# A change to a kernel

A Trainium2 kernel in raw Bass. Each change is traced through the code before it is run; then its result is given, and at the end why.

## The inputs

From the reference program:

~~~python
kernel_name = 'mk_adj_preln_d4_adj_r2_29eb0b'
~~~

The reference program's inputs, by name, type and shape:

~~~text
x: float32 [16, 512, 128]
adj: float32 [512, 512]
L0_gnn_Wg0: float32 [128, 128]
L0_gnn_bg0: float32 [128]
L0_gnn_Wg1: float32 [128, 128]
L0_gnn_bg1: float32 [128]
L0_gnn_Wih: float32 [4, 512, 128]
L0_gnn_Whh: float32 [4, 512, 128]
L0_gnn_bih: float32 [4, 512]
L0_gnn_bhh: float32 [4, 512]
L1_gnn_W: float32 [128, 128]
L1_gnn_a: float32 [256, 1]
L2_gnn_W1: float32 [256, 128]
L2_gnn_b1: float32 [256]
L2_gnn_g1: float32 [256]
L2_gnn_be1: float32 [256]
L2_gnn_W2: float32 [128, 256]
L2_gnn_b2: float32 [128]
L2_gnn_g2: float32 [128]
L2_gnn_be2: float32 [128]
L3_gnn_Wqkv: float32 [128, 384]
L3_gnn_Wo: float32 [128, 128]
~~~

## The kernel

This version passes the check below. Parts that the changes do not touch are left out, as marked.

~~~python
from contextlib import ExitStack
import concourse.bass as bass
from concourse import mybir
F32 = mybir.dt.float32
F32R = mybir.dt.float32r
ALU = mybir.AluOpType
ACT = mybir.ActivationFunctionType
P = 128
NB, T, D = 16, 512, 128
CH = T // P
SKIP = 4
HALVES = 2
MIX = 4
EPS = 1e-5
NEG = -1e30
SLOPE = 0.2
VECS = [("bih", 16), ("bg0", 1), ("b1", 2), ("g1", 2), ("be1", 2), ("b2", 1), ("g2", 1), ("be2", 1), ("a", 2)]
COL, _at = {}, 0
for _name, _n in VECS:
    COL[_name] = _at
    _at += _n
NVEC = _at
BHH_COL = 32
class Step:
    def __init__(self, j, slot, i=None, unroll=0):
        self.j, self.slot, self.i, self.unroll = j, slot, i, unroll
    def has(self, lag):
        return not isinstance(self.j, int) or 0 <= self.j - lag < NB
    def b(self, lag):
        return self.j - lag
    def ring(self, lag, n):
        return (self.slot - lag) % n
    def group(self, lag):
        at = (self.slot - lag) // MIX
        return at if self.i is None else self.i * (self.unroll // MIX) + at
    def member(self, lag):
        return (self.slot - lag) % MIX
    def from_(self, lag, n):
        return not isinstance(self.j, int) or self.j - lag >= n
def pipeline(eng, start, unroll, lags, step, between=lambda j: None, first=0):
    for j in range(first, start):
        step(Step(j, j))
        between(j)
    with eng.Fori(0, (NB - start) // unroll) as i:
        for k in range(unroll):
            step(Step(i * unroll + (start + k), start + k, i, unroll))
    for j in range(NB, NB + lags):
        step(Step(j, j))
        between(j)
def program(nc, x, adj, Wg0, bg0, Wg1, bg1, Wih, Whh, bih, bhh, gat_W, gat_a,
            W1, b1, g1, be1, W2, b2, g2, be2, Wqkv, Wo, out):
    ctx = ExitStack()
    with ctx:
        def sb(name, shape, dt=F32):
            return ctx.enter_context(nc.sbuf_tensor(name, shape, dt))
        def sem(name):
            return ctx.enter_context(nc.semaphore(name))
        bank = [ctx.enter_context(nc.psum_tensor(f"bank{i}", [P, 512], F32)) for i in range(8)]
        X = sb("x_stream", [P, NB, CH, D])
        A = sb("adj_rows", [P, CH, T])
        Ath = sb("adjT_hi", [P, CH, T], F32R)
        Atl = sb("adjT_lo", [P, CH, T], F32R)
        with nc.sbuf_tensor("col_hi", [P, NB, T], F32R) as Ch, nc.sbuf_tensor("col_lo", [P, NB, T], F32R) as Cl:
            pass
        ZK = sb("z_kept", [P, HALVES, NB, T])
# ... lines 66 to 69 left out
        V = sb("vec_cols", [P, 48])
# ... lines 71 to 111 left out
        SR = sb("scratch_r", [P, 8192], F32R)
        SF = sb("scratch_f", [P, 9728])
        Chm, Clm = (t.rearrange("p (n e) t -> p n (e t)", e=MIX).rearrange("p n (t e) -> p n t e", e=MIX)
                    for t in (Ch, Cl))
        def mixed(t, st, lag):
            return t[:, bass.ds(st.group(lag), 1), :, st.member(lag)].rearrange("p o t -> p (o t)")
# ... lines 118 to 137 left out
        N = carve(SF, 0, 4, CH, D)
# ... lines 139 to 155 left out
        TG = carve(SF, 0, 2, 4, T)
        CC = carve(SF, 4096, 2, T)
        TC = carve(SF, 5120, 2, T)
        HF = carve(SF, 6144, 2, T)
        TA = carve(SF, 7168, T)
        TB = carve(SF, 7680, T)
        HT = carve(SF, 9216, T)
        AG = carve(SF, 2560, T)
        U = carve(SF, 3072, 2, CH, T)
        PT = carve(SF, 7168, CH, T)
        NT = carve(SF, 2048, T)
# ... lines 167 to 169 left out
        RZ = carve(SF, 2048, 2, HALVES, T)
# ... lines 171 to 188 left out
        def apart(dve):
            pads.append(len(pads) % 32)
            dve.memset(pad[0:1, pads[-1]:pads[-1] + 1], 0.0)
        def ln_stats(dve, st, lag, nth):
            b, r = st.b(lag), st.ring(lag, 2)
            n = nth * NB + b
            if nth or st.from_(lag, 2):
                dve.wait_ge(ln_sums, n - 1)
            apart(dve)
            for c in range(CH):
                i = dve.bn_stats(stats[:, r, c, :], X[:, bass.ds(b, 1), c, :].rearrange("p o d -> p (o d)"))
            i.then_inc(ln_stats_done, 1)
# ... lines 201 to 224 left out
        def ln_apply(act, st, lag, nth, ring):
            b, r = st.b(lag), st.ring(lag, 2)
            n = nth * NB + b
            act.wait_ge(ln_scale_ready, n + 1)
            for c in range(CH):
                i = act.activation(N[:, st.ring(lag, ring), c, :],
                                   X[:, bass.ds(b, 1), c, :].rearrange("p o d -> p (o d)"),
                                   ACT.Relu, bias=nbias[:, r, c:c + 1], scale=rstd[:, r, c:c + 1])
            i.then_inc(ln_normed, 1)
        def product(pe, o, w, xv, first=True, last=True):
            pe.matmul(o, w[0], xv[0], start=first, stop=False)
            pe.matmul(o, w[0], xv[1], start=False, stop=False)
            return pe.matmul(o, w[1], xv[0], start=False, stop=last)
        def colb(t, b):
            return t[:, bass.ds(b, 1), :].rearrange("p o t -> p (o t)")
        def z_kept(h, b):
            return colb(ZK[:, h], b)
        def o_kept(b):
            return colb(ZK[:, 0], b)
# ... lines 244 to 249 left out
        ahat_tmp = sem("ahat_tmp")
        gate_mm = sem("gate_mm")
        cell_gates = sem("cell_gates")
        all_gates = sem("all_gates")
        cell_parts = sem("cell_parts")
        cell_new = sem("cell_new")
        cell_tanh = sem("cell_tanh")
        h_full, h_hi, h_split = sem("h_full"), sem("h_hi"), sem("h_split")
        def attention_events(name, events):
            return {k: sem(f"{name}_{k}") for k in events.split()}
        gat = attention_events("gat", "col t1 x_new t2 nt proj s1 s1_8 u e_top l_top bias relu v exp pt_mm pt_dve "
                               "pt_act ag_mm ag out_mm rden final")
        att = attention_events("att", "col t1 x_new t2 nt_hi nt w_hi w_split proj qt_hi qt sc u bias exp pt_mm "
                               "pt_dve pt_act ag_mm ag out_mm rden final")
        l2_hi, l2_split = sem("l2_h_hi"), sem("l2_h_split")
        l2_agg, l2_agg_hi, l2_agg_split = sem("l2_agg"), sem("l2_agg_hi"), sem("l2_agg_split")
        l2_z, l2_zkept, l2_zstats = sem("l2_z"), sem("l2_z_kept"), sem("l2_z_stats")
        bn_var, bn_rs, bn_ready = sem("bn_var"), sem("bn_rs"), sem("bn_ready")
        l2_relu = sem("l2_relu")
        l2_o, l2_o_stats, l2_kept = sem("l2_o"), sem("l2_o_stats"), sem("l2_o_kept")
        causal_ready, mask_ready = sem("causal_ready"), sem("mask_ready")
        out_dma = sem("out_dma")
        block = ctx.enter_context(nc.Block())
        GATES = (0, 2, 1, 3)
        def lstm_units(p):
            nb = {1: 1, 2: 2, 3: 2, 4: 4}[p]
            return nb, T // p, NB // (2 * nb)
        SUB, GAT0 = {1: 0}, {1: 0}
        for _p in range(1, SKIP + 1):
            _r = lstm_units(_p)[2]
            SUB[_p + 1] = SUB[_p] + _r * _p * 2
            GAT0[_p + 1] = GAT0[_p] + _r * 2 * (4 * _p - 1)
        def col_view(t, p, r, k, s):
            nb, nw, _ = lstm_units(p)
            n = nw * nb // MIX
            if p == 1:
                return t.rearrange("q g t e -> q (g t e)")[:, bass.ds(r * (2 * T) + k * T, T)]
            at, group = (0, r * 2 + k) if nb == MIX else (k * n, r)
            v = t[:, bass.ds(group, 1), at * p:(at + n) * p, :]
            return v.rearrange("q o (w s) e -> q (o w) s e", s=p)[:, :, s, :]
        def tile_view(v, p):
            nb, nw, _ = lstm_units(p)
            v = v[:, 0:nb * nw]
            return v if p == 1 else v.rearrange("q (w e) -> q w e", e=MIX)
        def lstm_loop(eng, body):
            for p in range(1, SKIP + 1):
                R_ = lstm_units(p)[2]
                after = (p + 1, 0) if 1 < p < SKIP else None
                body(p, 0, (p, 1) if p > 1 else None)
                if R_ > 2:
                    with eng.Fori(1, R_ - 1) as r:
                        body(p, r, (p, r + 1) if p > 1 else None)
                body(p, R_ - 1, after)
        def begun(p, r):
            return p > 2 or (p == 2 and not (isinstance(r, int) and r == 0))
        GROUPS = [("adj", 0), ("adj", 1), ("adj", 2), ("adj", 3), ("vec", 0), ("bg1", 0), ("rowsum", 0),
                  ("colsum", 0), ("diag", 0), ("deg", 0), ("tw", 0), ("dinv", 0), ("bnw", 0), ("fold", 0),
                  ("wih", 0), ("wih", 1), ("wih", 2), ("wih", 3), ("whh", 0), ("whh", 1), ("whh", 2),
                  ("ahat", 0), ("ahat", 1), ("ahat", 2), ("ahat", 3)]
        BANKS = [3, 4, 5, 6, 7, 7, 7] + [7] * 7 + [0, 1, 2, 3] + [1, 5, 7] + [4, 5, 6, 7]
        BEFORE_GCN, INPUT_WEIGHTS, STATE_WEIGHTS, A_HAT = range(0, 4), range(14, 18), range(18, 21), range(21, 25)
        WITH_GCN = {2: range(4, 7), 3: range(7, 8), 4: range(8, 9), 5: range(9, 11), 7: range(11, 14),
                    NB + 3: INPUT_WEIGHTS}
        L2_EARLY = {NB: range(0, 1), NB + 1: range(1, 2), NB + 2: range(2, 4), NB + 3: range(4, 6)}
        @block.sync
        def _(sp):
            xv = x.rearrange("b (c p) d -> p b c d", p=P)
            sp.dma_start(X[:, 0, :, :], xv[:, 0, :, :]).then_inc(in_x0, 16)
            sp.dma_start(A[:, :, :], adj.rearrange("(c p) s -> p c s", p=P)).then_inc(in_adj, 16)
            sp.dma_start(gcn_w32[:, 0, :], Wg0).then_inc(in_gcn_w, 16)
            sp.dma_start(gcn_w32[:, 1, :], Wg1).then_inc(in_gcn_w, 16)
            for q in range(4):
                for b in range(max(4 * q, 1), 4 * q + 4):
                    sp.dma_start(X[:, b, :, :], xv[:, b, :, :]).then_inc(in_x[q], 16)
                if q == 0:
                    r = 0
                    for ap, n in ((bih.rearrange("l (g d) -> (l g) d", d=P), 16), (bg0.rearrange("(o d) -> o d", o=1), 1),
                                  (b1.rearrange("(o d) -> o d", o=2), 2), (g1.rearrange("(o d) -> o d", o=2), 2),
                                  (be1.rearrange("(o d) -> o d", o=2), 2), (b2.rearrange("(o d) -> o d", o=1), 1),
                                  (g2.rearrange("(o d) -> o d", o=1), 1), (be2.rearrange("(o d) -> o d", o=1), 1),
                                  (gat_a.rearrange("(k o) u -> k (o u)", k=2), 2)):
                        sp.dma_start(vec_rows[r:r + n, :], ap).then_inc(in_vec, 16)
                        r += n
                    sp.dma_start(bhh_rows[0:16, :], bhh.rearrange("l (g d) -> (l g) d", d=P)).then_inc(in_vec, 16)
                    sp.dma_start(bg1_row[:, :], bg1.rearrange("(o d) -> o d", o=1)).then_inc(in_vec, 16)
                if q == 0:
                    sp.dma_start(gat_w[:, :], gat_W).then_inc(in_small, 16)
                    sp.dma_start(wo32[:, :], Wo).then_inc(in_small, 16)
                    sp.dma_start(stage_w[:, 0, :], gat_W).then_inc(in_small, 16)
                    sp.dma_start(stage_w[:, 4:6, :], W1.rearrange("(h p) d -> p h d", p=P)).then_inc(in_small, 16)
                    sp.dma_start(stage_w[:, 6:8, :], W2.rearrange("o (h d) -> o h d", h=2)).then_inc(in_small, 16)
                    sp.dma_start(stage_w[:, 1:4, :], Wqkv.rearrange("c (k d) -> c k d", k=3)).then_inc(in_small, 16)
            sp.dma_start(wih_rows[:, :, :], Wih.rearrange("l (g p) d -> p (l g) d", p=P)).then_inc(in_lstm, 16)
            sp.dma_start(whh_rows[:, :, :], Whh[1:SKIP].rearrange("l (g p) d -> p (l g) d", p=P)).then_inc(in_lstm, 16)
            sp.wait_ge(gat["final"], NB)
            sp.dma_start(A[:, :, :], adj.rearrange("(c p) s -> p c s", p=P)).then_inc(in_adj2, 16)
            ov = out.rearrange("b (c p) d -> p b c d", p=P)
            with sp.Fori(0, NB) as b:
                sp.wait_ge(att["final"], b + 1)
                sp.dma_start(ov[:, bass.ds(b, 1), :, :], X[:, bass.ds(b, 1), :, :]).then_inc(out_dma, 16)
            sp.wait_ge(out_dma, 16 * NB)
        @block.gpsimd
        def _(pool):
            pool.memset(ones[:, :], 1.0).then_inc(consts, 1)
            pool.memset(neg_half[:, :], -0.5).then_inc(consts, 1)
            pool.memset(d_eps[:, :], D * EPS).then_inc(consts, 1)
            pool.memset(quarter_d[:, :], D / 4).then_inc(consts, 1)
            pool.memset(sqrt_d[:, :], float(D) ** 0.5).then_inc(consts, 1)
            pool.wait_ge(consts, 1)
            pool.affine_select(out=ident[:, :], in_=ones[:, :], compare_op=ALU.is_equal, fill=0.0, base=0,
                               pattern=[[-1, P]], channel_multiplier=1).then_inc(consts, 1)
            pool.wait_ge(consts, 6)
            def gcn_step(st):
                if st.has(0):
                    ln_scale(pool, st, 0, 0)
            def gcn_between(j):
                if j == 5:
                    pool.wait_ge(deg_ready, 1)
                    pool.tensor_tensor(dinv[:, :], deg[:, :], neg_half[:, :], ALU.pow).then_inc(dinv_ready, 1)
            pipeline(pool, 8, 2, 0, gcn_step, gcn_between)
            def gat_step(st):
                if st.has(0):
                    b = st.b(0)
                    if isinstance(b, int) and b == 1:
                        pool.wait_ge(h_split, SUB[SKIP + 1])
                    if st.from_(0, 1):
                        pool.wait_ge(gat["t1"], b)
                    pool.tensor_tensor(HT, mixed(Chm, st, 0).bitcast(F32), mixed(Clm, st, 0).bitcast(F32),
                                       ALU.add).then_inc(gat["col"], 1)
                if st.has(1):
                    ln_scale(pool, st, 1, 1)
            pool.wait_ge(h_split, SUB[SKIP] + 2 * SKIP)
            pipeline(pool, 4, 4, 1, gat_step)
            pipeline(pool, 2, 2, 0, lambda st: ln_scale(pool, st, 0, 2))
            pool.wait_ge(bn_var, 1)
            pool.tensor_tensor(brs[:, 0:2], bve[:, 0:2], neg_half[:, 0:2], ALU.pow).then_inc(bn_rs, 1)
            pool.wait_ge(in_adj2, 16)
            for c in range(CH):
                blk = A[:, c, c * P:(c + 1) * P]
                pool.affine_select(out=blk, in_=blk, compare_op=ALU.is_ge, fill=NEG, base=0,
                                   pattern=[[-1, P]], channel_multiplier=1).then_inc(causal_ready, 1)
            pool.wait_ge(bn_var, 2)
            pool.tensor_tensor(brs[:, 2:3], bve[:, 2:3], neg_half[:, 0:1], ALU.pow).then_inc(bn_rs, 1)
            pipeline(pool, 2, 2, 0, lambda st: ln_scale(pool, st, 0, 3))
        @block.tensor
        def _(pe):
            pe.wait_ge(consts, 6)
            def transposes4(bk, srcs):
                for i, s in enumerate(srcs):
                    mm = pe.transpose(bank[bk][:, i * P:(i + 1) * P], s, ident[:, :])
                return mm
            def prepare(groups):
                for g in groups:
                    kind, c = GROUPS[g]
                    bk = bank[BANKS[g]]
                    if 4 <= g < INPUT_WEIGHTS[0] or g in A_HAT:
                        pe.wait_ge(prep_done, g if BANKS[g - 1] == BANKS[g] else g - c)
                    if g in INPUT_WEIGHTS and c == 3:
                        pe.wait_ge(gcn_z_sum, NB)
                    if g == STATE_WEIGHTS[0]:
                        pe.wait_ge(prep_done, INPUT_WEIGHTS[1] + 1)
                    if kind == "vec":
                        pe.wait_ge(in_vec, 16 * 11)
                        pe.transpose(bk[:, 0:NVEC], vec_rows[0:NVEC, :], ident[0:NVEC, 0:NVEC])
                        mm = pe.transpose(bk[:, BHH_COL:BHH_COL + 16], bhh_rows[0:16, :], ident[0:16, 0:16])
                    elif kind == "adj":
                        if c == 0:
                            pe.wait_ge(in_adj, 16)
                        mm = transposes4(BANKS[g], [A[:, t, c * P:(c + 1) * P] for t in range(CH)])
                    elif kind == "rowsum":
                        for c in range(CH):
                            pe.matmul(bk[:, :], ones_r[:, :], Ath[:, c, :], start=(c == 0), stop=False)
                            mm = pe.matmul(bk[:, :], ones_r[:, :], Atl[:, c, :], start=False, stop=(c == CH - 1))
                    elif kind == "colsum":
                        for c in range(CH):
                            mm = pe.matmul(bk[:, :], ones[:, :], A[:, c, :], start=(c == 0), stop=(c == CH - 1))
                    elif kind == "diag":
                        pe.wait_ge(diag_ready, 1)
                        mm = pe.matmul(bk[:, :], ones[:, :], diag_blocks.rearrange("p a b -> p (a b)"),
                                       start=True, stop=True)
                    elif kind == "bg1":
                        mm = pe.matmul(bk[:, 0:P], ones[0:1, :], bg1_row[:, :], start=True, stop=True)
                    elif kind == "tw":
                        pe.wait_ge(in_small, 16 * 6)
                        mm = transposes4(BANKS[g], [stage_w[:, i, :] for i in range(4)])
                    elif kind == "bnw":
                        mm = transposes4(BANKS[g], [stage_w[:, i, :] for i in range(4, 8)])
                    elif kind == "fold":
                        pe.matmul(bk[:, 0:2], tw[:, 0, :], V[:, COL["a"]:COL["a"] + 2], start=True, stop=True)
                        pe.matmul(bk[:, P:2 * P], tw[:, 1, :], tw[:, 2, :], start=True, stop=True)
                        mm = pe.matmul(bk[:, 2 * P:3 * P], tw[:, 3, :], wo32[:, :], start=True, stop=True)
                    elif kind == "deg":
                        mm = transposes4(BANKS[g], [deg_rows[:, c * P:(c + 1) * P] for c in range(CH)])
                    elif kind == "dinv":
                        pe.wait_ge(dinv_col, 1)
                        mm = transposes4(BANKS[g], [dinv_cols[:, c * P:(c + 1) * P] for c in range(CH)])
                    elif kind == "ahat":
                        pe.wait_ge(diag_ready, 2)
                        mm = transposes4(BANKS[g], [loops[:, c, :] if t == c else A[:, t, c * P:(c + 1) * P]
                                                    for t in range(CH)])
                    elif kind == "wih":
                        pe.wait_ge(in_lstm, 32)
                        mm = transposes4(BANKS[g], [wih_rows[:, 4 * c + k, :] for k in range(4)])
                    else:
                        mm = transposes4(BANKS[g], [whh_rows[:, 4 * c + k, :] for k in range(4)])
                    mm.then_inc(prep_mm, 1)
            prepare(BEFORE_GCN)
            pe.wait_ge(prep_done, CH)
            def gcn_step(st):
                if st.has(2):
                    b, r = st.b(2), st.ring(2, 2)
                    pe.wait_ge(gcn_h, b + 1)
                    if st.from_(2, 2):
                        pe.wait_ge(gcn_agg_split, b - 1)
                    for c in range(CH):
                        mm = product(pe, bank[r][:, :], (Hh[:, r, c, :], Hl[:, r, c, :]), (Ath[:, c, :], Atl[:, c, :]),
                                     c == 0, c == CH - 1)
                    mm.then_inc(gcn_agg, 1)
                if st.has(3):
                    b, r = st.b(3), st.ring(3, 2)
                    pe.wait_ge(gcn_agg_split, b + 1)
                    if st.from_(3, 2):
                        pe.wait_ge(gcn_z_sum, b - 1)
                    product(pe, bank[2 + r][:, :], (gcn_wh[:, 0, :], gcn_wl[:, 0, :]),
                            (Gh[:, r, :], Gl[:, r, :])).then_inc(gcn_z, 1)
                if st.has(4):
                    b, r = st.b(4), st.ring(4, 2)
                    pe.wait_ge(gcn_z_split, b + 1)
                    if st.from_(4, 2):
                        pe.wait_ge(gcn_y_sum, b - 1)
                    for c in range(CH):
                        cs = slice(c * P, (c + 1) * P)
                        mm = product(pe, bank[4 + r][:, cs], (Zh[:, r, cs], Zl[:, r, cs]),
                                     (gcn_wh[:, 1, :], gcn_wl[:, 1, :]))
                    mm.then_inc(gcn_y, 1)
                if st.has(5):
                    b, r = st.b(5), st.ring(5, 2)
                    pe.wait_ge(gcn_y_split, b + 1)
                    if st.from_(5, 1):
                        pe.wait_ge(gcn_o_split, b)
                    for c in range(CH):
                        mm = product(pe, bank[6][:, :], (Yh[:, r, c, :], Yl[:, r, c, :]), (Ath[:, c, :], Atl[:, c, :]),
                                     c == 0, c == CH - 1)
                    mm.then_inc(gcn_o, 1)
            pipeline(pe, 8, 2, 5, gcn_step, lambda j: prepare(WITH_GCN.get(j, ())))
            prepare(STATE_WEIGHTS)
            pe.wait_ge(gcn_o_split, NB)
            pe.wait_ge(prep_done, INPUT_WEIGHTS[-1] + 1)
            def lstm_pair(p, r, following):
                nb, nw, _ = lstm_units(p)
                if p == 2 and isinstance(r, int) and r == 0:
                    pe.wait_ge(prep_done, STATE_WEIGHTS[-1] + 1)
                if p > 1:
                    per = 2 * (p - 1) * nb // lstm_units(p - 1)[0]
                    pe.wait_ge(h_split, SUB[p - 1] + per * (r + 1))
                for s in range(p):
                    for k in range(2):
                        q = SUB[p] + (r * p + s) * 2 + k
                        if not (p == 1 and isinstance(r, int) and r == 0):
                            pe.wait_ge(all_gates, q - 1)
                        gates = [g for g in GATES if s > 0 or g != 1]
                        if p == 1 and k == 1 and isinstance(r, int) and r == 0:
                            pe.wait_ge(prep_done, STATE_WEIGHTS[-1] + 1)
                        xs = (col_view(Chm, p, r, k, s), col_view(Clm, p, r, k, s))
                        for g in gates:
                            o = tile_view(bank[4 * k + g], p)
                            gs = slice(g * P, (g + 1) * P)
                            mm = product(pe, o, (WXh[:, p - 1, gs], WXl[:, p - 1, gs]), xs, True, s == 0)
                            if s == 0:
                                mm.then_inc(gate_mm, 1)
                        if s > 0:
                            pe.wait_ge(h_split, q - 1)
                            hs = (tile_view(STh[:, k, :], p), tile_view(STl[:, k, :], p))
                            for g in gates:
                                o = tile_view(bank[4 * k + g], p)
                                gs = slice(g * P, (g + 1) * P)
                                product(pe, o, (WHh[:, p - 2, gs], WHl[:, p - 2, gs]), hs, False,
                                        True).then_inc(gate_mm, 1)
            lstm_loop(pe, lstm_pair)
            def back_to_rows(st, s):
                b = st.b(0)
                pe.wait_ge(s["col"], b + 1)
                if st.from_(0, 1):
                    pe.wait_ge(s["x_new"], b)
                transposes4(0, [HT[:, c * P:(c + 1) * P] for c in range(CH)]).then_inc(s["t1"], 1)
            def rows_to_col(st, s, nth):
                b, r = st.b(1), st.ring(1, 4)
                pe.wait_ge(ln_normed, nth * NB + b + 1)
                if st.from_(1, 1):
                    pe.wait_ge(s["nt"], b)
                transposes4(1, [N[:, r, c, :] for c in range(CH)]).then_inc(s["t2"], 1)
            def attend(st, s):
                b, r = st.b(4), st.ring(4, 4)
                pe.wait_ge(s["pt_act"], 2 * b + 2)
                pe.wait_ge(s["pt_dve"], 2 * b + 2)
                if st.from_(4, 1):
                    pe.wait_ge(s["final"], b)
                for c in range(CH):
                    t0 = 0 if s is gat else c * P
                    mm = pe.matmul(bank[7][:, t0:T], N[:, r, c, :], PT[:, c, t0:T], start=(c == 0), stop=(c == CH - 1))
                mm.then_inc(s["ag_mm"], 1)
            def project_out(st, s, w):
                pe.wait_ge(s["ag"], st.b(4) + 1)
                for c in range(CH):
                    mm = pe.matmul(bank[7][:, c * P:(c + 1) * P], AG[:, c * P:(c + 1) * P], w, start=True, stop=True)
                mm.then_inc(s["out_mm"], 1)
            def probs_t(st, s, c, bk):
                b = st.b(3)
                pe.wait_ge(s["exp"], 4 * b + c + 1)
                if c >= 2:
                    pe.wait_ge(s["pt_act"] if c % 2 == 0 else s["pt_dve"], 2 * b + 1)
                elif st.from_(3, 1):
                    pe.wait_ge(s["pt_act"] if c % 2 == 0 else s["pt_dve"], 2 * b)
                n = CH if s is gat else c + 1
                transposes4(bk + c % 2, [U[:, st.ring(3, 2), c, i * P:(i + 1) * P] for i in range(n)]
                            ).then_inc(s["pt_mm"], 1)
# ... lines 566 to 613 left out
            def gat_between(j):
                if j == 0:
                    prepare(A_HAT)
                if j == NB + 2:
                    pe.wait_ge(gat["s1"], NB)
                    pe.wait_ge(gat["u"], CH * NB)
                for k in L2_EARLY.get(j, ()):
                    l2_step(Step(k, k))
            pe.wait_ge(all_gates, SUB[SKIP + 1])
            pipeline(pe, 8, 4, 4, gat_step, gat_between)
            pipeline(pe, 6, 2, 3, l2_step, first=6)
            def l2b_step(st):
                b, r = st.b(0), st.ring(0, 2)
                pe.wait_ge(l2_relu, b + 1)
                if st.from_(0, 2):
                    pe.wait_ge(l2_kept, b - 1)
                for h in range(HALVES):
                    mm = pe.matmul(bank[6 + r][:, :], w2_cols[:, h, :], RZ[:, r, h, :], start=(h == 0),
                                   stop=(h == HALVES - 1))
                mm.then_inc(l2_o, 1)
            pipeline(pe, 4, 2, 0, l2b_step)
            def att_step(st):
                def scores(c):
                    b, r = st.b(2), st.ring(2, 2)
                    w = (c + 1) * P
                    if c >= 2 or st.from_(2, 1):
                        pe.wait_ge(att["u"], 4 * b + c - 1)
                    q = slice(c * P, w)
                    product(pe, bank[3 + c % 2][:, 0:w], (QTh[:, r, q], QTl[:, r, q]),
                            (NTh[:, r, 0:w], NTl[:, r, 0:w])).then_inc(att["sc"], 1)
# ... lines 644 to 668 left out
                    probs_t(st, att, 2, 5)
                    probs_t(st, att, 3, 5)
            pe.wait_ge(att["w_split"], 1)
            pe.wait_ge(l2_kept, NB)
            pipeline(pe, 8, 4, 4, att_step)
        @block.scalar
        def _(act):
            act.wait_ge(consts, 6)
            act.activation(s1x[:, 0:1], ones[:, 0:1], ACT.Tanh)
            act.activation(ones_r[:, :], ones[:, :], ACT.Copy).then_inc(prep_hi, 1)
            act.wait_ge(in_gcn_w, 32)
            act.activation(gcn_wh[:, :, :], gcn_w32[:, :, :], ACT.Copy).then_inc(prep_hi, 1)
            def prepare(groups):
                for g in groups:
                    kind, c = GROUPS[g]
                    bk = bank[BANKS[g]][:, :]
                    if kind in ("adj", "bnw", "wih", "whh"):
                        act.wait_ge(prep_mm, g + 1)
                    if kind == "adj":
                        i = act.activation(Ath[:, c, :], bk, ACT.Copy)
                    elif kind == "bnw":
                        i = act.activation(bn_wh[:, :, :].rearrange("p a b -> p (a b)"), bk[:, 0:HALVES * P], ACT.Copy)
                    elif kind == "wih":
                        i = act.activation(WXh[:, c, :], bk, ACT.Copy, scale=1.0 if c == 0 else 0.5)
                    elif kind == "whh":
                        i = act.activation(WHh[:, c, :], bk, ACT.Copy, scale=0.5)
                    elif kind == "ahat":
                        act.wait_ge(ahat_tmp, c + 1)
                        i = act.activation(Ath[:, c, :], Th[:, c, :], ACT.Copy)
                    else:
                        continue
                    i.then_inc(prep_hi, 1)
            def gcn_step(st):
                if st.has(1):
                    b = st.b(1)
                    if st.from_(1, 2):
                        act.wait_ge(gcn_h, b - 1)
                    ln_apply(act, st, 1, 0, 2)
                if st.has(2):
                    b, r = st.b(2), st.ring(2, 2)
                    act.wait_ge(gcn_agg, b + 1)
                    if st.from_(2, 2):
                        act.wait_ge(gcn_z, b - 1)
                    act.activation(Gh[:, r, :], bank[r][:, :], ACT.Copy).then_inc(gcn_agg_hi, 1)
                if st.has(3):
                    b, r = st.b(3), st.ring(3, 2)
                    act.wait_ge(gcn_z_sum, b + 1)
                    if st.from_(3, 2):
                        act.wait_ge(gcn_y, b - 1)
                    act.activation(Zh[:, r, :], T1[:, r, :], ACT.Relu).then_inc(gcn_z_hi, 1)
                if st.has(4):
                    b, r = st.b(4), st.ring(4, 2)
                    act.wait_ge(gcn_y_sum, b + 1)
                    if st.from_(4, 2):
                        act.wait_ge(gcn_o, b - 1)
                    act.activation(Yh[:, r, :, :].rearrange("p a b -> p (a b)"), T2[:, r, :],
                                   ACT.Copy).then_inc(gcn_y_hi, 1)
                if st.has(5):
                    b = st.b(5)
                    act.wait_ge(gcn_o, b + 1)
                    act.activation(mixed(Chm, st, 5), bank[6][:, :], ACT.Relu).then_inc(gcn_o_hi, 1)
            pipeline(act, 8, 4, 5, gcn_step, lambda j: prepare(BEFORE_GCN if j == 0 else WITH_GCN.get(j, ())))
            prepare(STATE_WEIGHTS)
            def gates(p, r, s, k):
                q = SUB[p] + (r * p + s) * 2 + k
                order = [g for g in GATES if s > 0 or g != 1]
                base = GAT0[p] + r * 2 * (4 * p - 1) + (k * 3 if s == 0 else 6 + (s - 1) * 8 + k * 4)
                if not (p == 1 and isinstance(r, int) and r == 0):
                    act.wait_ge(h_full, q - 1)
                for n, g in enumerate(order):
                    act.wait_ge(gate_mm, base + n + 1)
                    i = act.activation(tile_view(TG[:, k, g, :], p), tile_view(bank[4 * k + g], p), ACT.Tanh,
                                       bias=lstm_bias[:, p - 1, g:g + 1], scale=1.0 if g == 2 else 0.5)
                    if n == len(order) - 2:
                        i.then_inc(cell_gates, 1)
                i.then_inc(all_gates, 1)
            def tanh_c(p, r, s, k):
                q = SUB[p] + (r * p + s) * 2 + k
                act.wait_ge(cell_new, q + 1)
                act.activation(tile_view(TC[:, k, :], p), tile_view(CC[:, k, :], p), ACT.Tanh,
                               scale=0.5).then_inc(cell_tanh, 1)
            def lstm_pair(p, r, following):
                for s in range(p):
                    for k in range(2):
                        if s + k > 0 or not begun(p, r):
                            gates(p, r, s, k)
                        if following and s == p - 1 and k == 1:
                            gates(*following, 0, 0)
                        if p > 1:
                            tanh_c(p, r, s, k)
                        elif k == 1:
                            tanh_c(p, r, 0, 0)
                            tanh_c(p, r, 0, 1)
            lstm_loop(act, lstm_pair)
            def pt_copy(st, lag, c, s, bk):
                b = st.b(lag)
                act.wait_ge(s["pt_mm"], 4 * b + c + 1)
                if c == 0 and st.from_(lag, 1):
                    act.wait_ge(s["ag_mm"], b)
                n = CH if s is gat else c + 1
                act.activation(PT[:, 0:n, c * P:(c + 1) * P],
                               bank[bk][:, 0:n * P].rearrange("p (a b) -> p a b", b=P), ACT.Copy).then_inc(s["pt_act"], 1)
            def exp_row(st, lag, c, s):
                b, r = st.b(lag), st.ring(lag, 2)
                w = T if s is gat else (c + 1) * P
                if c == 0:
                    act.wait_ge(s["bias"], b + 1)
                    if s is gat:
                        act.wait_ge(s["v"], 4 * b + 4)
                    if st.from_(lag, 2):
                        act.wait_ge(s["rden"], b - 1)
                act.activation(U[:, r, c, 0:w], U[:, r, c, 0:w], ACT.Exp, bias=soft_b[:, r, c:c + 1],
                               accum_out=den[:, r, c:c + 1]).then_inc(s["exp"], 1)
            def attended(st, lag, s):
                b = st.b(lag)
                act.wait_ge(s["ag_mm"], b + 1)
                if st.from_(lag, 1):
                    act.wait_ge(s["out_mm"], b)
                act.activation(AG, bank[7][:, :], ACT.Copy).then_inc(s["ag"], 1)
            def gat_step(st):
                def relu_part(c):
                    b = st.b(2)
                    if c == 0:
                        act.wait_ge(gat["s1_8"], b + 1)
                    act.wait_ge(gat["u"], 4 * b + c + 1)
                    if c >= 1 or st.from_(2, 1):
                        act.wait_ge(gat["v"], 4 * b + c)
                    act.activation(bank[6][:, :], U[:, st.ring(2, 2), c, :], ACT.Relu, bias=s1x[:, c:c + 1],
                                   scale=1.0 - SLOPE).then_inc(gat["relu"], 1)
# ... lines 798 to 835 left out
            def gat_between(j):
                if j == 0:
                    prepare(A_HAT)
                for k in L2_EARLY.get(j, ()):
                    if k == 1:
                        act.wait_ge(gat["ag_mm"], NB - 2)
                    l2_step(Step(k, k))
            act.wait_ge(h_split, SUB[SKIP + 1])
            pipeline(act, 8, 4, 4, gat_step, gat_between)
            pipeline(act, 6, 2, 3, l2_step, first=6)
            def l2b_step(st):
                b, r = st.b(0), st.ring(0, 2)
                if st.from_(0, 2):
                    act.wait_ge(l2_o, b - 1)
                for h in range(HALVES):
                    i = act.activation(RZ[:, r, h, :], z_kept(h, b), ACT.Relu, bias=bbi[:, h:h + 1],
                                       scale=bsc[:, h:h + 1])
                i.then_inc(l2_relu, 1)
            act.wait_ge(bn_ready, 1)
            pipeline(act, 4, 2, 0, l2b_step)
            def att_step(st):
                if st.has(4):
# ... lines 858 to 887 left out
            act.wait_ge(bn_ready, 2)
            pipeline(act, 8, 4, 5, att_step)
        @block.vector
        def _(dve):
            n = [0]
            def then(i):
                n[0] += 1
                i.then_inc(dve_chain, 1)
                dve.wait_ge(dve_chain, n[0])
            hi = [2]
            def split_lo(dst, src, hi_ap, scale=None):
                hi[0] += 1
                dve.wait_ge(prep_hi, hi[0])
                h = hi_ap.bitcast(F32)
                if scale is None:
                    i = dve.tensor_tensor(dst, src, h, ALU.subtract)
                else:
                    i = dve.scalar_tensor_tensor(out=dst, in0=src, scalar=scale, in1=h, op0=ALU.mult, op1=ALU.subtract)
                return i
            def prepare_gcn():
                dve.wait_ge(prep_hi, 2)
                then(dve.tensor_tensor(gcn_wl[:, :, :], gcn_w32[:, :, :], gcn_wh[:, :, :].bitcast(F32), ALU.subtract))
                prepare(BEFORE_GCN)
                for c in range(CH):
                    i = dve.tensor_tensor(diag_blocks[:, c, :], A[:, c, c * P:(c + 1) * P], ident[:, :], ALU.mult)
                i.then_inc(diag_ready, 1)
            def prepare(groups):
                for g in groups:
                    kind, c = GROUPS[g]
                    bk = bank[BANKS[g]][:, :]
                    if kind not in ("adj", "bnw", "wih", "whh"):
                        dve.wait_ge(prep_mm, g + 1)
                    if kind == "vec":
                        then(dve.tensor_copy(V[:, 0:NVEC], bk[:, 0:NVEC]))
                        then(dve.tensor_copy(V[:, BHH_COL:BHH_COL + 16], bk[:, BHH_COL:BHH_COL + 16]))
                        lb = lstm_bias[:, :, :].rearrange("p a b -> p (a b)")
                        then(dve.tensor_tensor(lb, V[:, 0:16], V[:, BHH_COL:BHH_COL + 16], ALU.add))
                        for s in (slice(0, 2), slice(3, 4)):
                            then(dve.tensor_scalar(lstm_bias[:, :, s], lstm_bias[:, :, s], 0.5, None, ALU.mult))
                        i = dve.tensor_copy(s1[:, 0:1], V[:, 0:1])
                    elif kind == "adj":
                        i = split_lo(Atl[:, c, :], bk, Ath[:, c, :])
                    elif kind == "rowsum":
                        then(dve.tensor_copy(deg_rows, bk))
                        i = dve.tensor_scalar(bias_deg, deg_rows, V[:, COL["bg0"]:COL["bg0"] + 1], None, ALU.mult)
                    elif kind == "colsum":
                        i = dve.tensor_tensor(deg_t, bk, deg_rows, ALU.add)
                    elif kind == "diag":
                        dve.wait_ge(prep_done, g)
                        i = dve.scalar_tensor_tensor(out=deg_rows, in0=deg_t, scalar=1.0, in1=bk, op0=ALU.add,
                                                     op1=ALU.subtract)
                    elif kind == "bg1":
                        i = dve.tensor_copy(bg1_all[:, :], bk[:, 0:P])
                    elif kind == "tw":
                        i = dve.tensor_copy(tw.rearrange("p a b -> p (a b)"), bk)
                    elif kind == "bnw":
                        split_lo(bn_wl[:, :, :].rearrange("p a b -> p (a b)"), bk[:, 0:HALVES * P],
                                 bn_wh[:, :, :].rearrange("p a b -> p (a b)"))
                        i = dve.tensor_copy(w2_cols[:, :, :].rearrange("p a b -> p (a b)"), bk[:, HALVES * P:4 * P])
                    elif kind == "fold":
                        then(dve.tensor_copy(gat_v[:, :], bk[:, 0:2]))
                        then(dve.tensor_scalar(gat_v2[:, :], ones[:, :], gat_v[:, 1:2], None, ALU.mult))
                        then(dve.tensor_scalar(w_qk[:, :], bk[:, P:2 * P], float(D) ** -0.5, None, ALU.mult))
                        i = dve.tensor_copy(w_vo[:, :], bk[:, 2 * P:3 * P])
                    elif kind == "deg":
                        dve.tensor_copy(deg[:, :], bk.rearrange("p (c q) -> p c q", q=P)[:, :, 0]).then_inc(deg_ready, 1)
                        i = dve.tensor_copy(s1[:, 0:1], ones[:, 0:1])
                    elif kind == "dinv":
                        i = dve.tensor_copy(dinv_all, bk)
                    elif kind == "ahat":
                        dve.scalar_tensor_tensor(out=Th[:, c, :], in0=bk, scalar=dinv[:, c:c + 1], in1=dinv_all,
                                                 op0=ALU.mult, op1=ALU.mult).then_inc(ahat_tmp, 1)
                        continue
                    elif kind == "wih":
                        i = split_lo(WXl[:, c, :], bk, WXh[:, c, :], 1.0 if c == 0 else 0.5)
                    else:
                        i = split_lo(WHl[:, c, :], bk, WHh[:, c, :], 0.5)
                    i.then_inc(prep_done, 1)
            def inverse_roots():
                dve.wait_ge(dinv_ready, 1)
                for c in range(CH):
                    i = dve.tensor_scalar(dinv_cols[:, c * P:(c + 1) * P], ones[:, :], dinv[:, c:c + 1], None, ALU.mult)
                i.then_inc(dinv_col, 1)
            def gcn_step(st):
                if st.has(0):
                    b, r = st.b(0), st.ring(0, 2)
                    if isinstance(st.j, int) and st.j == 0:
                        dve.wait_ge(in_x0, 16)
                    elif isinstance(st.j, int):
                        dve.wait_ge(in_x[st.j // 4], 64 if st.j >= 4 else 48)
                    else:
                        for q in range(1, 4):
                            dve.wait_ge(in_x[q], 64)
                    ln_stats(dve, st, 0, 0)
                if st.has(1):
                    b, r = st.b(1), st.ring(1, 2)
                    dve.wait_ge(ln_normed, b + 1)
                    if st.from_(1, 2):
                        dve.wait_ge(gcn_agg, b - 1)
                    dve.tensor_copy(Hh[:, r, :, :], N[:, r, :, :]).then_inc(gcn_hh, 1)
                    dve.wait_ge(gcn_hh, b + 1)
                    dve.tensor_tensor(Hl[:, r, :, :], N[:, r, :, :], Hh[:, r, :, :].bitcast(F32),
                                      ALU.subtract).then_inc(gcn_h, 1)
                if st.has(2):
                    b, r = st.b(2), st.ring(2, 2)
                    dve.wait_ge(gcn_agg_hi, b + 1)
                    dve.tensor_tensor(Gl[:, r, :], bank[r][:, :], Gh[:, r, :].bitcast(F32),
                                      ALU.subtract).then_inc(gcn_agg_split, 1)
                if st.has(3):
                    b, r = st.b(3), st.ring(3, 2)
                    dve.wait_ge(gcn_z, b + 1)
                    dve.tensor_tensor(T1[:, r, :], bank[2 + r][:, :], bias_deg, ALU.add).then_inc(gcn_z_sum, 1)
                if st.has(4):
                    b, r = st.b(4), st.ring(4, 2)
                    dve.wait_ge(gcn_y, b + 1)
                    dve.tensor_tensor(T2[:, r, :].rearrange("p (a b) -> p a b", b=P),
                                      bank[4 + r][:, :].rearrange("p (a b) -> p a b", b=P),
                                      bg1_all[:, None, :].to_broadcast([P, CH, P]), ALU.add).then_inc(gcn_y_sum, 1)
                if st.has(3):
                    b, r = st.b(3), st.ring(3, 2)
                    dve.wait_ge(gcn_z_hi, b + 1)
                    dve.scalar_tensor_tensor(out=Zl[:, r, :], in0=T1[:, r, :], scalar=0.0,
                                             in1=Zh[:, r, :].bitcast(F32), op0=ALU.max,
                                             op1=ALU.subtract).then_inc(gcn_z_split, 1)
                if st.has(4):
                    b, r = st.b(4), st.ring(4, 2)
                    dve.wait_ge(gcn_y_hi, b + 1)
                    dve.tensor_tensor(Yl[:, r, :, :].rearrange("p a b -> p (a b)"), T2[:, r, :],
                                      Yh[:, r, :, :].rearrange("p a b -> p (a b)").bitcast(F32),
                                      ALU.subtract).then_inc(gcn_y_split, 1)
                if st.has(5):
                    b = st.b(5)
                    dve.wait_ge(gcn_o_hi, b + 1)
                    dve.scalar_tensor_tensor(out=mixed(Clm, st, 5), in0=bank[6][:, :], scalar=0.0,
                                             in1=mixed(Chm, st, 5).bitcast(F32), op0=ALU.max,
                                             op1=ALU.subtract).then_inc(gcn_o_split, 1)
            def gcn_between(j):
                if j == 0:
                    prepare_gcn()
                prepare(WITH_GCN.get(j, ()))
                if j == 6:
                    inverse_roots()
            pipeline(dve, 8, 4, 5, gcn_step, gcn_between)
            prepare(STATE_WEIGHTS)
            def cell(p, r, s, k):
                q = SUB[p] + (r * p + s) * 2 + k
                ti, tg, tf = (tile_view(TG[:, k, g, :], p) for g in (0, 2, 1))
                cc = tile_view(CC[:, k, :], p)
                dve.wait_ge(cell_gates, q + 1)
                if s == 0:
                    dve.scalar_tensor_tensor(out=cc, in0=ti, scalar=1.0, in1=tg, op0=ALU.add,
                                             op1=ALU.mult).then_inc(cell_new, 1)
                    return
                ta, tb = tile_view(TA, p), tile_view(TB, p)
                dve.scalar_tensor_tensor(out=ta, in0=ti, scalar=1.0, in1=tg, op0=ALU.add, op1=ALU.mult)
                dve.scalar_tensor_tensor(out=tb, in0=tf, scalar=1.0, in1=cc, op0=ALU.add,
                                         op1=ALU.mult).then_inc(cell_parts, 1)
                dve.wait_ge(cell_parts, PARTS[p] + (r * (p - 1) + s - 1) * 2 + k + 1)
                dve.scalar_tensor_tensor(out=cc, in0=tb, scalar=0.5, in1=ta, op0=ALU.mult,
                                         op1=ALU.add).then_inc(cell_new, 1)
            def h_value(p, r, s, k):
                q = SUB[p] + (r * p + s) * 2 + k
                dve.wait_ge(all_gates, q + 1)
                dve.wait_ge(cell_tanh, q + 1)
                dve.scalar_tensor_tensor(out=tile_view(HF[:, k, :], p), in0=tile_view(TG[:, k, 3, :], p), scalar=1.0,
                                         in1=tile_view(TC[:, k, :], p), op0=ALU.add, op1=ALU.mult).then_inc(h_full, 1)
            def h_parts(p, r, s, k):
                if s < p - 1:
                    return tile_view(STh[:, k, :], p), tile_view(STl[:, k, :], p)
                return col_view(Chm, p, r, k, s), col_view(Clm, p, r, k, s)
            def h_high(p, r, s, k):
                dve.wait_ge(h_full, SUB[p] + (r * p + s) * 2 + k + 1)
                dve.tensor_copy(h_parts(p, r, s, k)[0], tile_view(HF[:, k, :], p)).then_inc(h_hi, 1)
            def h_low(p, r, s, k):
                dve.wait_ge(h_hi, SUB[p] + (r * p + s) * 2 + k + 1)
                dh, dl = h_parts(p, r, s, k)
                dve.tensor_tensor(dl, tile_view(HF[:, k, :], p), dh.bitcast(F32), ALU.subtract).then_inc(h_split, 1)
            def lstm_pair(p, r, following):
                for s in range(p):
                    for k in range(2):
                        if s + k > 0 or not begun(p, r):
                            cell(p, r, s, k)
                        if following and s == p - 1 and k == 1:
                            cell(*following, 0, 0)
                        if p > 1:
                            h_value(p, r, s, k)
                            h_high(p, r, s, k)
                            h_low(p, r, s, k)
                        elif k == 1:
                            for part in (h_value, h_high, h_low):
                                part(p, r, 0, 0)
                                part(p, r, 0, 1)
            PARTS = {1: 0}
            for p in range(1, SKIP + 1):
                PARTS[p + 1] = PARTS[p] + lstm_units(p)[2] * 2 * (p - 1)
            lstm_loop(dve, lstm_pair)
            def xb(b):
                return X[:, bass.ds(b, 1), :, :].rearrange("p o c d -> p (o c d)")
            def pt_copy(st, c, s, bk):
                b = st.b(3)
                dve.wait_ge(s["pt_mm"], 4 * b + c + 1)
                if c == 1 and st.from_(3, 1):
                    dve.wait_ge(s["ag_mm"], b)
                m = CH if s is gat else c + 1
                dve.tensor_copy(PT[:, 0:m, c * P:(c + 1) * P],
                                bank[bk + 1][:, 0:m * P].rearrange("p (a b) -> p a b", b=P)).then_inc(s["pt_dve"], 1)
            def inverse_sums(st, s):
                b, r = st.b(4), st.ring(4, 2)
                if st.from_(4, 1):
                    dve.wait_ge(s["final"], b)
                dve.reciprocal(rden[:, :], den[:, r, :]).then_inc(s["rden"], 1)
            def add_out(st, s):
                b = st.b(4)
                dve.wait_ge(s["rden"], b + 1)
                dve.wait_ge(s["out_mm"], b + 1)
                for c in range(CH):
                    xc = X[:, bass.ds(b, 1), c, :].rearrange("p o d -> p (o d)")
                    i = dve.scalar_tensor_tensor(out=xc, in0=bank[7][:, c * P:(c + 1) * P], scalar=rden[:, c:c + 1],
                                                 in1=xc, op0=ALU.mult, op1=ALU.add)
                i.then_inc(s["final"], 1)
            def gat_step(st):
                def u_row(c):
                    b, r = st.b(2), st.ring(2, 2)
                    dve.tensor_tensor_reduce(U[:, r, c, :], bank[2 + r][:, :], A[:, c, :], 1.0, NEG, ALU.add,
                                             ALU.max, top[:, c:c + 1]).then_inc(gat["u"], 1)
                def v_row(c):
                    b, r = st.b(2), st.ring(2, 2)
                    dve.wait_ge(gat["relu"], 4 * b + c + 1)
                    dve.scalar_tensor_tensor(out=U[:, r, c, :], in0=U[:, r, c, :], scalar=SLOPE, in1=bank[6][:, :],
                                             op0=ALU.mult, op1=ALU.add).then_inc(gat["v"], 1)
# ... lines 1118 to 1198 left out
            def gat_between(j):
                if j == 0:
                    prepare(A_HAT)
                if j == 1:
                    for g in A_HAT:
# ... lines 1204 to 1207 left out
                    dve.wait_ge(mask_ready, 1)
                for k in L2_EARLY.get(j, ()):
                    l2_step(Step(k, k))
            pipeline(dve, 8, 4, 4, gat_step, gat_between)
            dve.wait_ge(gat["final"], NB)
            pipeline(dve, 6, 2, 3, l2_step, first=6)
            def bn_params(lo, hi_, gain, beta, bias, k):
                w = slice(lo, hi_)
# ... lines 1216 to 1228 left out
            def l2b_step(st):
                b, r = st.b(0), st.ring(0, 2)
                dve.wait_ge(l2_o, b + 1)
                apart(dve)
                dve.bn_stats(bst2[:, bass.ds(b, 1), :].rearrange("p o s -> p (o s)"),
                             bank[6 + r][:, :]).then_inc(l2_o_stats, 1)
                dve.tensor_copy(o_kept(b), bank[6 + r][:, :]).then_inc(l2_kept, 1)
            pipeline(dve, 4, 2, 0, l2b_step)
            dve.wait_ge(l2_o_stats, NB)
            then(dve.bn_aggr(bmv[:, 2, :], bst2[:, :, :].rearrange("p b s -> p (b s)")))
# ... lines 1239 to 1252 left out
                def low(dst, bk, high):
                    return dve.tensor_tensor(dst, bank[bk][:, :], high.bitcast(F32), ALU.subtract)
# ... lines 1255 to 1289 left out
            dve.wait_ge(causal_ready, CH)
            pipeline(dve, 8, 4, 4, att_step)
INPUTS = ["x", "adj", "L0_gnn_Wg0", "L0_gnn_bg0", "L0_gnn_Wg1", "L0_gnn_bg1", "L0_gnn_Wih", "L0_gnn_Whh",
          "L0_gnn_bih", "L0_gnn_bhh", "L1_gnn_W", "L1_gnn_a", "L2_gnn_W1", "L2_gnn_b1", "L2_gnn_g1", "L2_gnn_be1",
          "L2_gnn_W2", "L2_gnn_b2", "L2_gnn_g2", "L2_gnn_be2", "L3_gnn_Wqkv", "L3_gnn_Wo"]
def kernel(**inputs):
# ... lines 1296 to 1300 left out
    for name in INPUTS:
        a = np.ascontiguousarray(inputs[name])
        arrays[f"in_{name}"] = a
        args.append(nc.dram_tensor(f"in_{name}", a.shape, mybir.dt.from_np(a.dtype), kind="ExternalInput").ap())
    args.append(nc.dram_tensor("out_x", (NB, T, D), F32, kind="ExternalOutput").ap())
# ... lines 1306 to 1309 left out
~~~

## The check

Each version is built for the chip and then run in the instruction-level simulator with its race detector on. The run must end, and the outputs must be finite and agree with the reference within bounds. A version can fail by a data race, a semaphore race, a deadlock, NaN or inf, wrong values, a read of memory that it has not written, or a refusal by the build. The simulator fills memory that was never written with NaN and refuses most reads of bytes that still belong to an earlier tile.

## Change 1, to the kernel above

~~~diff
--- before.py
+++ after.py
@@ -308,8 +308,8 @@
                   ("ahat", 0), ("ahat", 1), ("ahat", 2), ("ahat", 3)]
         BANKS = [3, 4, 5, 6, 7, 7, 7] + [7] * 7 + [0, 1, 2, 3] + [1, 5, 7] + [4, 5, 6, 7]
         BEFORE_GCN, INPUT_WEIGHTS, STATE_WEIGHTS, A_HAT = range(0, 4), range(14, 18), range(18, 21), range(21, 25)
-        WITH_GCN = {2: range(4, 7), 3: range(7, 8), 4: range(8, 9), 5: range(9, 11), 7: range(11, 14),
-                    NB + 3: INPUT_WEIGHTS}
+        WITH_GCN = {2: range(4, 7), 3: range(7, 8), 4: range(8, 9), 5: range(9, 10), 6: range(10, 11), 7: range(11, 12),
+                    8: range(12, 13), 9: range(13, 14), NB + 3: INPUT_WEIGHTS}
         L2_EARLY = {NB: range(0, 1), NB + 1: range(1, 2), NB + 2: range(2, 4), NB + 3: range(4, 6)}
         @block.sync
         def _(sp):
@@ -491,7 +491,7 @@
                         mm = product(pe, bank[6][:, :], (Yh[:, r, c, :], Yl[:, r, c, :]), (Ath[:, c, :], Atl[:, c, :]),
                                      c == 0, c == CH - 1)
                     mm.then_inc(gcn_o, 1)
-            pipeline(pe, 8, 2, 5, gcn_step, lambda j: prepare(WITH_GCN.get(j, ())))
+            pipeline(pe, 10, 2, 5, gcn_step, lambda j: prepare(WITH_GCN.get(j, ())))
             prepare(STATE_WEIGHTS)
             pe.wait_ge(gcn_o_split, NB)
             pe.wait_ge(prep_done, INPUT_WEIGHTS[-1] + 1)
@@ -727,7 +727,7 @@
                     b = st.b(5)
                     act.wait_ge(gcn_o, b + 1)
                     act.activation(mixed(Chm, st, 5), bank[6][:, :], ACT.Relu).then_inc(gcn_o_hi, 1)
-            pipeline(act, 8, 4, 5, gcn_step, lambda j: prepare(BEFORE_GCN if j == 0 else WITH_GCN.get(j, ())))
+            pipeline(act, 12, 4, 5, gcn_step, lambda j: prepare(BEFORE_GCN if j == 0 else WITH_GCN.get(j, ())))
             prepare(STATE_WEIGHTS)
             def gates(p, r, s, k):
                 q = SUB[p] + (r * p + s) * 2 + k
@@ -1027,7 +1027,7 @@
                 prepare(WITH_GCN.get(j, ()))
                 if j == 6:
                     inverse_roots()
-            pipeline(dve, 8, 4, 5, gcn_step, gcn_between)
+            pipeline(dve, 12, 4, 5, gcn_step, gcn_between)
             prepare(STATE_WEIGHTS)
             def cell(p, r, s, k):
                 q = SUB[p] + (r * p + s) * 2 + k
~~~

### Trace

1. Diff, by hunk.
 - `WITH_GCN`: groups 9 and 10 (deg, tw) move from j=5 to j=5 and j=6. Groups 11, 12 and 13 (dinv, bnw, fold) move from j=7 to j=7, 8 and 9. `NB + 3` stays. Bank 7; semaphores `prep_mm`, `prep_done`, `prep_hi`.
 - PE pipeline: start 8 becomes 10, unroll 2.
 - ACT pipeline: start 8 becomes 12, unroll 4.
 - DVE pipeline: start 8 becomes 12, unroll 4.

2. Do the loops still cover each batch once? PE: j=0..9 in Python, then (16-10)//2=3 trips, covering 10..15. ACT and DVE: 0..11, then (16-12)//4=1 trip, covering 12..15. Each epilogue is 16..20. `between` is not called inside the Fori, so each key must be below the start: 9 < 10 on PE, 9 < 12 on ACT and DVE. `NB + 3`=19 is in the epilogue. No group is lost. Pool keeps start 8, and its only between action is at j=5.

3. Do ring and group indices survive? PE at slot 10, lag 5: ring (10-5)%2=1, batch 5. A trip adds 2, so parity holds. ACT/DVE at slots 12..15, lag 5 are batches 7..10: `group` gives 7//4=1, then 2,2,2 with i=0; `member` gives 3,0,1,2. Python steps j=8..11 give batches 3..6: groups 0,1,1,1, members 3,0,1,2. `from_` uses the integer j in the prelude and is true in the loop, where every batch is at least 5 on PE and 7 on ACT/DVE. All right.

4. Input waits. Python j=8..11 now waits `in_x[2]` at 64; q=2 loads four batches, 4*16=64. The trip waits for q=3 at 64, which covers 12..15.

5. Does the bank-7 handshake hold? PE waits `prep_done >= g` because `BANKS[g - 1] == BANKS[g]` for 9..13. Group 9 waits 9 and is emitted at PE j=5; DVE copies `deg` and increments to 10. Group 10 waits 10 at j=6; the tw copy makes 11. Group 11 waits 11 and `dinv_col`. Group 12 waits 12, group 13 waits 13. For bnw, ACT reads bank 7 and increments `prep_hi`; DVE's `split_lo` waits for it and the later `w2_cols` copy increments `prep_done`. VectorE is a strict FIFO, per the Trainium skill's TensorE page, and the increment is on the last reader, so fold overwrites bank 7 after both readers.

6. Counts in `prep_hi`: 2 before, then adj 3..6, bnw 7, wih 8..11, whh 12..14. ACT and DVE both meet bnw at j=8, in the same order. `hi[0]` is thus 7 for bnw. The `then` chain in fold runs at j=9, which is unrolled, so `n[0]` is a plain count.

7. Can moving tw to j=6 cross `inverse_roots` and deadlock? DVE at j=6 runs `prepare` (tw), then `inverse_roots`, which waits `dinv_ready`. Pool's j=5 action waits `deg_ready`, incremented at DVE j=5. PE reaches tw after its step 6, needing `prep_done` 10 and `in_small` 96; six DMAs give 96. Then dinv at PE j=7 meets `dinv_col` from DVE j=6. No cycle.

8. Does the interleaving deadlock at j=8 and 9? PE step 9 needs `gcn_h` for batch 7 (DVE lag 1, j=8), `gcn_agg_split` batch 6 (lag 2, j=8), `gcn_z_split` batch 5 (lag 3, j=8), `gcn_y_split` batch 4 (lag 4, j=8), all issued in DVE step 8. DVE step 8 needs PE step 8, which precedes PE's bnw. PE's bnw needs `prep_done` 12, from DVE's between at j=7. ACT's bnw wait needs `prep_mm` 13, from PE after step 8. DVE's fold at j=9 needs PE after step 9. Dependence runs only forward.

9. Are GCN banks disturbed? The GCN steps use banks 0..6 only, so later bank-7 groups do not meet them. Whh group 20 takes bank 7 after PE waited `prep_done` 16, above fold's 14.

10. Who reads the delayed results? Fold reads `tw` after `prep_done` 13 and `V` from group 4. `dinv_all` is read at A_HAT, `bn_wl`, `w2_cols` and `gat_v` in layers after the GCN; DVE has passed j=9 in order. The carves of `stage_w`, `tw` and `dinv_cols` are left out, so an overlap with buffers first written at steps 8 or 9 cannot be tested. `Chm` group 1 is first written at j=9 (batch 4), just before fold; nothing printed places a preparation buffer there.

11. Does `apart` change? DVE has 16 calls instead of 12 for the first norm, and pad columns wrap at 32. `ln_stats` counts use b, not the call count.

12. Weighing: no fault is found. The riskiest new access is fold's write of bank 7 after bnw at j=9, closed by `pe.wait_ge(prep_done, g if BANKS[g - 1] == BANKS[g] else g - c)`. The remaining doubt is the unseen carves. The forecast is a pass.

Verdict before the run: it passes the check (chance of passing: 90 in 100).

### Result

The version passed the check.

## Why change 1 passed

A near version read memory that it had not written, or went out of bounds:

~~~text
RuntimeError: Attempt to read data for sbuf tensor col_hi (id: 10) accessed memory that's partially uninitialized
~~~

From that version to this one:

~~~diff
--- before.py
+++ after.py
@@ -728,5 +728,5 @@
                     act.wait_ge(gcn_o, b + 1)
                     act.activation(mixed(Chm, st, 5), bank[6][:, :], ACT.Relu).then_inc(gcn_o_hi, 1)
-            pipeline(act, 10, 2, 5, gcn_step, lambda j: prepare(BEFORE_GCN if j == 0 else WITH_GCN.get(j, ())))
+            pipeline(act, 12, 4, 5, gcn_step, lambda j: prepare(BEFORE_GCN if j == 0 else WITH_GCN.get(j, ())))
             prepare(STATE_WEIGHTS)
             def gates(p, r, s, k):
@@ -1028,5 +1028,5 @@
                 if j == 6:
                     inverse_roots()
-            pipeline(dve, 10, 2, 5, gcn_step, gcn_between)
+            pipeline(dve, 12, 4, 5, gcn_step, gcn_between)
             prepare(STATE_WEIGHTS)
             def cell(p, r, s, k):
~~~

The most fragile place is the column store. `mixed` picks its slice by `st.group(lag)` and `st.member(lag)`. In a Fori, `group` advances by `self.i * (self.unroll // MIX)` and `member` uses only the slot, so with MIX = 4 a loop that uses `mixed` and runs more than one trip needs an unroll that is a multiple of 4. This rule comes from the code.

The near version gave ACT and DVE `10, 2`: three trips, slots 10 and 11, and 2 // 4 = 0. At lag 5 every trip wrote group 1, members 1 and 2. Batches 7 to 10 never reached their own places, group 1 member 3 and group 2 members 0 to 2; the epilogue resumes at batch 11. That fits "col_hi ... partially uninitialized". The message names no reading instruction; likely it is an LSTM matmul at p = 1, r = 2, where `col_view` first takes columns of `Chm` group 1 (r = 0 and 1 read group 0, which is complete).

This version's `12, 4` has one trip, i = 0, slots 12 to 15, which lands on exactly those four places. PE may keep unroll 2, since its printed `gcn_step` uses only `ring(lag, 2)` and never `mixed`. The moved weight groups stay ordered on bank 7 by `pe.wait_ge(prep_done, ...)`, and their keys stay below each start, so no `between` is skipped.

The trace in hindsight. The forecast was right. Step 3 decided it: slots 12 to 15 at lag 5 give groups 1, 2, 2, 2 and members 3, 0, 1, 2, recounted and correct. It took i = 0 from the single trip of step 2 and did not state the `unroll // MIX` rule that the near version broke. Step 10 leaves out that fold itself reads `gat_v`, for `gat_v2`, in order through `then`. Step 10 rested on left-out carves; the pass settles that doubt for the simulator's check of this version only, not on a chip.

To carry over. When a change alters the start or unroll of a software pipeline, evaluate every index helper at each slot and trip: here `self.unroll // MIX` becomes 0 at unroll 2, so an engine that writes through `mixed` over several trips needs a multiple of MIX.
